# A change to a kernel

A Trainium2 kernel in raw Bass. Each change is traced through the code before it is run; then its result is given, and at the end why.

## The inputs

The reference program's inputs, by name, type and shape:

~~~text
x: float32 [12500, 128]
src: int32 [200000]
dst: int32 [200000]
edge_attr_64: float32 [200000, 64]
edge_weight1: float32 [200000, 1]
L0_gnn_u: float32 [8, 32]
L0_gnn_W1a: float32 [192, 128]
L0_gnn_b1a: float32 [128]
L0_gnn_W1b: float32 [128, 128]
L0_gnn_b1b: float32 [128]
L0_gnn_W2a: float32 [256, 128]
L0_gnn_b2a: float32 [128]
L0_gnn_W2b: float32 [128, 128]
L0_gnn_b2b: float32 [128]
L1_gnn_lin0_w: float32 [128, 128]
L1_gnn_lin0_b: float32 [128]
L1_gnn_lin1_w: float32 [128, 128]
L1_gnn_lin1_b: float32 [128]
L1_gnn_conv_w: float32 [3, 128, 128]
L1_gnn_conv_b: float32 [3, 128]
L1_gnn_bn_gamma: float32 [3, 128]
L1_gnn_bn_beta: float32 [3, 128]
L1_gnn_bn_mean: float32 [3, 128]
L1_gnn_bn_var: float32 [3, 128]
~~~

## The kernel

This version passes the check below. Parts that the changes do not touch are left out, as marked.

~~~python
from contextlib import ExitStack
import numpy as np
import concourse.bass as bass
from concourse import mybir
ALU = mybir.AluOpType
ACT = mybir.ActivationFunctionType
AXX = mybir.AxisListType.X
F32 = mybir.dt.float32
I32 = mybir.dt.int32
P = 128
FEATURES = 128
EDGE_FEATURES = 64
TILES = 8
EDGES = TILES * P
HALF = TILES // 2
CHUNK = 512
QUARTERS = CHUNK // P
WINDOW = 2 * P
TABLES = 4
LATER = 1024.0
EPS = 1e-5
LAYERS = 3
RING = 4
def sizes(nodes, edges):
    chunks = -(-(nodes + 1 + WINDOW) // CHUNK)
    supers = -(-edges // EDGES)
    return (chunks + chunks % 2) * CHUNK, supers + -supers % RING
def build(nc, nodes, edges, ins, out):
    NP, SUPERS = sizes(nodes, edges)
    NCHUNK = NP // CHUNK
    ROWW = FEATURES + 1
    TROWS = NP + P
    p_table = nc.dram_tensor("p_table", [NP, FEATURES], F32, kind="Internal").ap()
    g_table = nc.dram_tensor("g_table", [NP, FEATURES], F32, kind="Internal").ap()
    x1_rows = nc.dram_tensor("x1_rows", [NP, FEATURES], F32, kind="Internal").ap()
# ... lines 36 to 43 stand in the diff
        ones = sb("ones", [P, P])
        later = sb("later", [P, P])
        iota_w = sb("iota_w", [P, WINDOW])
        part2 = sb("part2", [P, 2])
        spare = sb("spare", [P, 1])
        eps = sb("eps", [P, 1])
# ... lines 50 to 55 left out
        lin0 = sb("lin0", [P, FEATURES])
        lin1 = sb("lin1", [P, FEATURES])
        conv = sb("conv", [P, LAYERS, FEATURES])
        b1a_r = sb("b1a_r", [P, FEATURES])
        b1b_r = sb("b1b_r", [P, FEATURES])
        b2b_r = sb("b2b_r", [P, FEATURES])
        lin1b_r = sb("lin1b_r", [P, FEATURES])
        cols = sb("cols", [P, 2 + 5 * LAYERS])
        bn_s = sb("bn_s", [P, LAYERS])
        bn_b = sb("bn_b", [P, LAYERS])
        bn_t = sb("bn_t", [P, LAYERS])
        bn_d = sb("bn_d", [P, LAYERS])
        first_i = sb("first_i", [1, SUPERS], I32)
        first = sb("first", [P, SUPERS], I32)
        starts = sb("starts", [P, NP // WINDOW])
        wide = sb("wide", [P, 1], I32)
        setup(nc, locals(), ins, p_table, sums, NP, NCHUNK, TROWS)
        find_wide(nc, locals(), ins, SUPERS)
# ... lines 74 to 86 stand in the diff
    rows = [(t["b1b_r"], "b1b"), (t["b2b_r"], "b2b"), (t["lin1b_r"], "lin1_b")]
    squares = [(t["w1e"], ins["W1a"][FEATURES:, :]), (t["w1b"], ins["W1b"]),
               (t["w2x"], ins["W2a"][0:FEATURES, :]), (t["w2g"], ins["W2a"][FEATURES:, :]),
               (t["w2b"], ins["W2b"]), (t["lin0"], ins["lin0_w"]), (t["lin1"], ins["lin1_w"])]
    flat = TROWS * (FEATURES + 1) // P
    with ExitStack() as ctx:
        xc = ctx.enter_context(nc.sbuf_tensor("xc", [P, 2, CHUNK], F32))
        pr = ctx.enter_context(nc.sbuf_tensor("pr", [P, 2, QUARTERS, FEATURES], F32))
        ps = [ctx.enter_context(nc.psum_tensor(f"ps{b}", [P, QUARTERS, FEATURES], F32)) for b in range(2)]
        sem = lambda name: ctx.enter_context(nc.semaphore(name))
        weights_in, rest_in = sem("weights_in"), sem("rest_in")
        x_in = [sem(f"x_in{b}") for b in range(2)]
        stored = [sem(f"p_stored{b}") for b in range(2)]
        zeroed, cleared = sem("zeroed"), sem("cleared")
        made, multiplied, biased = sem("made"), sem("multiplied"), sem("biased")
# ... lines 102 to 183 left out
            nc.vector.tensor_tensor(t["bn_b"][:, :], t["bn_d"][:, :], beta, ALU.add)
# ... lines 185 to 198 left out
def find_wide(nc, t, ins, SUPERS):
    with ExitStack() as ctx:
        def sb(name, shape, dt=F32):
            return ctx.enter_context(nc.sbuf_tensor(name, shape, dt))
# ... lines 203 to 214 left out
            nc.vector.tensor_tensor(place[:, :, :], dst_c[:, :, :], t["first"][:, :].unsqueeze(2).to_broadcast([P, SUPERS, TILES]),
                                    ALU.subtract).then_inc(steps, 1)
# ... lines 217 to 237 left out
def visits(eng, wide, n, slot, windows, carrier):
    if not wide:
        yield n, slot, None
        return
    eng.sem_inc(carrier, 1)
    with eng.Fori(0, windows // 2) as v:
        for s in range(2):
            yield n * windows + v * 2 + s, s, v * 2 + s
def message_pass(nc, t, ins, p_table, sums, SUPERS):
# ... lines 247 to 252 stand in the diff
        src_b = sb("src_b", [P, 2, TILES, P], I32)
        dst_b = sb("dst_b", [P, 2, EDGES], I32)
        src_c = sb("src_c", [P, 2, TILES], I32)
        attr = sb("attr", [EDGE_FEATURES, 2, EDGES])
        window = sb("window", [P, 2, 2, FEATURES])
# ... lines 258 to 266 left out
        total = sb("total", [P, 2, TILES, FEATURES + 1])
        target = sb("target", [P, 2, TILES], I32)
        ps_rows = [ctx.enter_context(nc.psum_tensor(f"ps_rows{h}", [P, HALF, FEATURES], F32)) for h in range(2)]
        ps_total = [ctx.enter_context(nc.psum_tensor(f"ps_total{h}", [P, HALF, FEATURES], F32)) for h in range(2)]
        ps_degree = ctx.enter_context(nc.psum_tensor("ps_degree", [P, WINDOW], F32))
        sem = lambda name: ctx.enter_context(nc.semaphore(name))
        index_in = [sem(f"index_in{b}") for b in range(2)]
        attr_in = [sem(f"attr_in{b}") for b in range(2)]
        window_in = [sem(f"window_in{b}") for b in range(2)]
        index_free, attr_free, visited = sem("index_free"), sem("attr_free"), sem("visited")
        nodes_ready, picks_ready, degree_ready = sem("nodes_ready"), sem("picks_ready"), sem("degree_ready")
        degree_summed, degree_added = sem("degree_summed"), sem("degree_added")
# ... lines 279 to 285 stand in the diff
        @block.sync
        def _(sp):
            def program(wide):
                with sp.Fori(0, SUPERS // 2) as i:
                    for b in range(2):
                        n = i * 2 + b
                        sp.wait_ge(index_free, n + 1)
                        sp.dma_start(dst_b[:, b, :], ins["dst_flat"][:, bass.ds(n * EDGES, EDGES)].to_broadcast([P, EDGES])).then_inc(index_in[b], 16)
# ... lines 294 to 410 left out
        def _(act):
            def program(wide):
                with act.Fori(0, SUPERS // 2) as i:
                    for b in range(2):
                        n = i * 2 + b
                        for h in range(2):
                            last = (n + 1) * WINDOWS - 1 if wide else n
# ... lines 418 to 423 left out
            act.sem_inc(rows_ready, 2)
            act.sem_inc(total_ready, 2)
            each_way(act, t, program)
        @block.gpsimd
        def _(pool):
            pool.sem_inc(total_free, 1)
            for k in range(TABLES):
                pool.dma_start(sums[k][NP + P - 1:, 0:1], ones[0:1, 0:1]).then_inc(added[k], 16)
# ... lines 432 to 448 stand in the diff
                pool.wait_ge(added[k], SUPERS * (16 * TILES // TABLES) + 16)
def degree_roots(nc, dinv):
    with ExitStack() as ctx:
        rooted = ctx.enter_context(nc.semaphore("rooted"))
        block = ctx.enter_context(nc.Block())
        @block.scalar
        def _(act):
            nc.scalar.activation(dinv[:, :], dinv[:, :], ACT.Sqrt, bias=1.0).then_inc(rooted, 1)
        @block.vector
# ... lines 458 to 614 stand in the diff
    dve.wait_ge(stat, c * QUARTERS + QUARTERS)
    dve.sem_inc(stat_seen, 1)
    for q in range(QUARTERS):
        nc.vector.bn_aggr(moments[:, q, :], stats[:, q, :]).then_inc(mom, 1)
    dve.wait_ge(mom, c * QUARTERS + QUARTERS)
# ... lines 620 to 626 stand in the diff
            "dst_in": [sem(f"dst_in{b}") for b in range(2)], "rows_in": [sem(f"rows_in{r}") for r in range(RING)]}
def convolve(nc, t, ins, g_table, SUPERS, layer, sems):
# ... lines 629 to 634 stand in the diff
        src_c, dst_c = sb("gsrc", [P, RING, TILES], I32), sb("gdst", [P, 2, TILES], I32)
        place = sb("place", [P, 2, TILES])
        pick = sb("gpick", [P, 2, TILES, WINDOW])
        rows = sb("grows", [P, RING, TILES, FEATURES])
        ps = [ctx.enter_context(nc.psum_tensor(f"gps{layer}_{b}", [P, WINDOW], F32)) for b in range(2)]
# ... lines 640 to 646 stand in the diff
        def _(sp):
            with sp.Fori(0, SUPERS // RING) as i:
                for r in range(RING):
                    n = i * RING + r + done
                    at = bass.ds((i * RING + r) * TILES, TILES)
                    sp.wait_ge(rows_used, n + 1)
                    sp.dma_start(src_c[:, r, :], ins["src_cols"][:, at]).then_inc(src_in[r], 16)
# ... lines 654 to 656 left out
        def _(pool):
# ... lines 658 to 695 left out
        def _(pe):
            def program(wide):
                with pe.Fori(0, SUPERS // RING) as i:
                    for r in range(RING):
# ... lines 700 to 702 left out
                        for m, s, w in visits(pe, wide, n, b, WINDOWS, carrier):
                            pe.wait_ge(picked, m + 1)
                            pe.wait_ge(added, m + 1)
                            for q in range(TILES):
                                last = nc.tensor.matmul(ps[s][:, :], rows[:, r, q, :], pick[:, s, q, :], start=(q == 0), stop=(q == TILES - 1))
# ... lines 708 to 711 left out
            if layer == 0:
                pe.sem_inc(summed, 2)
                pe.sem_inc(rows_used, RING)
                pe.sem_inc(added, 2)
            each_way(pe, t, program)
def project_semaphores(sem):
    return {**{x: sem(x + "_p") for x in "scaled h_ready hs_ready projected g_ready acc_ready".split()},
            "g_stored": [sem(f"g_stored_p{b}") for b in range(2)]}
# ... lines 720 to 725 stand in the diff
        t_c, h_c, hs_c, g_rows = sb("t_c", [P, 2, CHUNK]), sb("h_c", [P, 2, CHUNK]), sb("hs_c", [P, 2, CHUNK]), sb("g_rows", [P, 2] + spread[1:])
        pr = [ctx.enter_context(nc.psum_tensor(f"pr{layer}_{b}", spread, F32)) for b in range(2)]
        pc = [ctx.enter_context(nc.psum_tensor(f"pc{layer}_{b}", [P, CHUNK], F32)) for b in range(2)]
        scaled, h_ready, hs_ready, projected, g_ready, acc_ready, g_stored = (
            sems[x] for x in "scaled h_ready hs_ready projected g_ready acc_ready g_stored".split())
        done = layer * NCHUNK
# ... lines 732 to 863 stand in the diff
    from concourse.bass_utils import run_bass_kernel_spmd
    a = {k: np.asarray(v) for k, v in inputs.items()}
    nodes, edges = a["x"].shape[0], a["src"].shape[0]
    NP, SUPERS = sizes(nodes, edges)
    EP = SUPERS * EDGES
    def padded(v, rows, fill=0):
        return np.concatenate([v, np.full((rows - v.shape[0],) + v.shape[1:], fill, v.dtype)])
# ... lines 871 to 883 left out
    ins = {k[3:]: nc.dram_tensor(k, v.shape, mybir.dt.from_np(v.dtype), kind="ExternalInput").ap() for k, v in arrays.items()}
# ... lines 885 to 888 left out
~~~

## The check

Each version is built for the chip and then run in the instruction-level simulator with its race detector on. The run must end, and the outputs must be finite and agree with the reference within bounds. A version can fail by a data race, a semaphore race, a deadlock, NaN or inf, wrong values, a read of memory that it has not written, or a refusal by the build. The simulator fills memory that was never written with NaN and refuses most reads of bytes that still belong to an earlier tile.

## Change 1, to the kernel above

~~~diff
--- before.py
+++ after.py
@@ -36,8 +36,10 @@
     sums = [nc.dram_tensor(f"sums{k}", [TROWS, ROWW], F32, kind="Internal").ap() for k in range(TABLES)]
     whole = ExitStack()
     with whole:
-        def sb(name, shape, dt=F32, ctx=whole):
-            return ctx.enter_context(nc.sbuf_tensor(name, shape, dt))
+        def sb(name, shape, dt=F32):
+            return whole.enter_context(nc.sbuf_tensor(name, shape, dt))
+        sem = lambda name: whole.enter_context(nc.semaphore(name))
+        carrier = sem("carrier")
         acc = sb("acc", [P, NP])
         dinv = sb("dinv", [P, NP])
         ident = sb("ident", [P, P])
@@ -74,13 +76,12 @@
         message_pass(nc, locals(), ins, p_table, sums, SUPERS)
         degree_roots(nc, dinv)
         update_nodes(nc, locals(), ins, sums, x1_rows, g_table, NCHUNK)
-        sem = lambda name: whole.enter_context(nc.semaphore(name))
         convolve_sems, project_sems = convolve_semaphores(sem), project_semaphores(sem)
         for layer in range(LAYERS):
             convolve(nc, locals(), ins, g_table, SUPERS, layer, convolve_sems)
             if layer + 1 < LAYERS:
                 project(nc, locals(), g_table, NCHUNK, layer, project_sems)
-        finish(nc, locals(), x1_rows, out, nodes, NCHUNK)
+        finish(nc, locals(), x1_rows, out, NCHUNK)
 def setup(nc, t, ins, p_table, sums, NP, NCHUNK, TROWS):
     acc, dinv, ident, ones, later = t["acc"], t["dinv"], t["ident"], t["ones"], t["later"]
     w1x, b1a_r = t["w1x"], t["b1a_r"]
@@ -247,6 +248,7 @@
     dinv, ident, ones, w1e = t["dinv"], t["ident"], t["ones"], t["w1e"]
     NP = dinv.shape[1]
     WINDOWS = NP // WINDOW
+    carrier = t["carrier"]
     with ExitStack() as ctx:
         def sb(name, shape, dt=F32):
             return ctx.enter_context(nc.sbuf_tensor(name, shape, dt))
@@ -279,7 +281,7 @@
         same_ready, marked_ready, steps = sem("same_ready"), sem("marked_ready"), sem("steps")
         target_ready = sem("target_ready")
         rows_ready, total_done, total_ready = (sem(x) for x in ("rows_ready", "total_done", "total_ready"))
-        total_free, issued, carrier = sem("total_free"), sem("issued"), sem("carrier")
+        total_free, issued = sem("total_free"), sem("issued")
         added = [sem(f"added{k}") for k in range(TABLES)]
         CREDIT = 4
         block = ctx.enter_context(nc.Block())
@@ -432,17 +434,13 @@
             with pool.Fori(0, SUPERS // 2) as i:
                 for b in range(2):
                     n = i * 2 + b
-                    for k in range(TABLES):
-                        pool.wait_ge(added[k], n * (16 * TILES // TABLES) + 16)
-                    pool.sem_inc(total_free, 1)
                     pool.wait_ge(target_ready, n + 1)
-                    pool.wait_ge(total_ready, n * 2 + 4)
-                    pool.sem_inc(issued, 1)
                     for q in range(TILES):
                         k = q % TABLES
-                        if q >= TABLES:
-                            pool.wait_ge(added[k], (n * (TILES // TABLES) + q // TABLES) * 16 + 16)
-                            pool.sem_inc(issued, 1)
+                        if q % HALF == 0:
+                            pool.wait_ge(total_ready, n * 2 + q // HALF + 3)
+                        pool.wait_ge(added[k], (n * (TILES // TABLES) + q // TABLES) * 16 + 16)
+                        pool.sem_inc(total_free if q == TABLES - 1 else issued, 1)
                         pool.indirect_dma_start(sums[k], bass.IndirectOffsetOnAxis(ap=target[:, b, q:q + 1], axis=0),
                                                 total[:, b, q, :], None, compute_op=ALU.add).then_inc(added[k], 16)
             for k in range(TABLES):
@@ -458,157 +456,236 @@
         def _(dve):
             dve.wait_ge(rooted, 1)
             nc.vector.reciprocal(dinv[:, :], dinv[:, :])
+def pipeline(eng, chunks, depth, step):
+    def at(k, slot, first, end):
+        def live(d):
+            if (first and k < d) or (end and k - d >= chunks):
+                return None
+            return k - d, (slot - d) % 2, (k - d - (slot - d) % 2) // 2
+        return live
+    for k in range(depth):
+        step(k, at(k, k % 2, True, False))
+    if chunks > depth:
+        with eng.Fori(0, (chunks - depth) // 2) as i:
+            for slot in range(2):
+                k = i * 2 + slot + depth
+                step(k, at(k, slot, False, False))
+    for k in range(chunks, chunks + depth):
+        step(k, at(k, k % 2, False, True))
 def update_nodes(nc, t, ins, sums, x1_rows, g_table, NCHUNK):
     ident, dinv, acc = t["ident"], t["dinv"], t["acc"]
     b2a, lin0_b = t["cols"][:, 0:1], t["cols"][:, 1:2]
     spread = [P, QUARTERS, FEATURES]
+    carrier = t["carrier"]
     with ExitStack() as ctx:
         def sb(name, shape, dt=F32):
             return ctx.enter_context(nc.sbuf_tensor(name, shape, dt))
         part = sb("part", [P, 2, TABLES, QUARTERS, FEATURES + 1])
         x_cols, x_rows = sb("x_cols", [P, 2, CHUNK]), sb("x_rows", [P, 2] + spread[1:])
-        total01, total23, total = (sb(x, [P, QUARTERS, FEATURES + 1]) for x in ("total01", "total23", "total_n"))
-        x_bias = sb("x_bias", spread)
+        total01, total23 = sb("total01", [P, QUARTERS, FEATURES + 1]), sb("total23", [P, QUARTERS, FEATURES + 1])
+        total = sb("total_n", [P, 2, QUARTERS, FEATURES + 1])
+        x_bias = sb("x_bias", [P, 2] + spread[1:])
         count = sb("count", [P, 3, QUARTERS])
-        scale_d, some_d = sb("scale_d", spread), sb("some_d", spread)
+        scale_d, some_d = sb("scale_d", [P, 2] + spread[1:]), sb("some_d", [P, 2] + spread[1:])
         mean_c, agg_c, mid_c, x1_c, h_c, hs_c = (sb(x, [P, CHUNK]) for x in ("mean_c", "agg_c", "mid_c", "x1_c", "h_c", "hs_c"))
-        res, x1 = sb("res", spread), sb("x1", spread)
-        g_rows = sb("g_rows", spread)
-        stats, moments, dev, inv = norm_tiles(sb)
-        pa = ctx.enter_context(nc.psum_tensor("pa", spread, F32))
-        pb = ctx.enter_context(nc.psum_tensor("pb", spread, F32))
-        pc = ctx.enter_context(nc.psum_tensor("pc", spread, F32))
+        res, x1 = sb("res", spread), sb("x1", [P, 2] + spread[1:])
+        g_rows = sb("g_rows", [P, 2] + spread[1:])
+        stats, moments, dev, inv, shift = norm_tiles(sb)
+        pa, pb, pt, pl, pc, pd = (ctx.enter_context(nc.psum_tensor(x, spread, F32)) for x in ("pa", "pb", "pt", "pl", "pc", "pd"))
         flat = lambda ps: ps[:, :, :].rearrange("p q n -> p (q n)")
         sem = lambda name: ctx.enter_context(nc.semaphore(name))
-        in_ = [sem(f"node_in{b}") for b in range(2)]
-        (slots_free, pair01, pair23, biased, summed, clipped, inverted, diagonals, meaned, mean_ready, agged, agg_ready,
-         mixed, mid_ready, outed, res_ready, stat, stat_seen, mom, dev_ready, inv_ready, x1_ready, turned, x1c_ready, lined, h_ready,
-         hs_ready, projected, g_ready, acc_ready) = (sem(x) for x in (
-            "slots_free pair01 pair23 biased summed clipped inverted diagonals meaned mean_ready agged agg_ready mixed "
-            "mid_ready outed res_ready stat stat_seen mom dev_ready inv_ready x1_ready turned x1c_ready lined h_ready hs_ready "
-            "projected g_ready acc_ready").split())
-        x1_stored, g_stored = sem("x1_stored"), sem("g_stored")
+        part_in, x_in, x1_stored, g_stored = ([sem(f"{x}{b}") for b in range(2)] for x in ("part_in", "nx_in", "x1_stored", "g_stored"))
+        (pair01, pair23, biased, summed, clipped, inverted, diagonals, meaned, mean_ready, agged, agg_ready,
+         mixed, mid_ready, outed, res_ready, stat, stat_seen, mom, dev_ready, inv_ready, shift_ready, x1_ready, turned, x1c_ready,
+         lined, h_ready, hs_ready, projected, g_ready, acc_ready) = (sem(x) for x in (
+            "pair01 pair23 biased summed clipped inverted diagonals meaned mean_ready agged agg_ready mixed "
+            "mid_ready outed res_ready stat stat_seen mom dev_ready inv_ready shift_ready x1_ready turned x1c_ready lined h_ready "
+            "hs_ready projected g_ready acc_ready").split())
         block = ctx.enter_context(nc.Block())
         @block.sync
         def _(sp):
-            with sp.Fori(0, NCHUNK // 2) as i:
-                for b in range(2):
-                    c = i * 2 + b
+            def step(k, live):
+                if live(0):
+                    c, b, _ = live(0)
                     at = bass.ds(c * CHUNK, CHUNK)
-                    sp.wait_ge(slots_free, c + 1)
-                    for k in range(TABLES):
-                        sp.dma_start(part[:, b, k, :, :], sums[k][at, :].rearrange("(q p) n -> p q n", p=P)).then_inc(in_[b], 16)
-                    sp.dma_start(x_cols[:, b, :], ins["xT"][:, at]).then_inc(in_[b], 16)
-                    sp.dma_start(x_rows[:, b, :, :], ins["x"][at, :].rearrange("(q p) n -> p q n", p=P)).then_inc(in_[b], 16)
+                    sp.wait_ge(summed, c + 1)
+                    sp.wait_ge(pair23, c + 1)
+                    for j in range(TABLES):
+                        sp.dma_start(part[:, b, j, :, :], sums[j][at, :].rearrange("(q p) n -> p q n", p=P)).then_inc(part_in[b], 16)
+                    sp.wait_ge(mid_ready, c + 1)
+                    sp.wait_ge(biased, c + 1)
+                    sp.dma_start(x_cols[:, b, :], ins["xT"][:, at]).then_inc(x_in[b], 16)
+                    sp.dma_start(x_rows[:, b, :, :], ins["x"][at, :].rearrange("(q p) n -> p q n", p=P)).then_inc(x_in[b], 16)
+                if live(3):
+                    c, b, _ = live(3)
+                    sp.wait_ge(g_ready, c + 2)
+                    sp.sem_inc(carrier, 1)
+                    sp.dma_start(g_table[bass.ds(c * CHUNK, CHUNK), :].rearrange("(q p) n -> p q n", p=P),
+                                 g_rows[:, b, :, :]).then_inc(g_stored[b], 16)
+            pipeline(sp, NCHUNK, 4, step)
+            for b in range(2):
+                sp.wait_ge(g_stored[b], NCHUNK // 2 * 16 + 16)
         @block.gpsimd
         def _(pool):
-            with pool.Fori(0, NCHUNK // 2) as i:
-                for b in range(2):
-                    c = i * 2 + b
-                    pool.wait_ge(in_[b], (i + 1) * 96)
-                    pool.wait_ge(slots_free, c + 2)
+            def step(k, live):
+                if live(0):
+                    c, b, used = live(0)
+                    pool.wait_ge(part_in[b], used * 16 * TABLES + 16 * TABLES)
+                    pool.wait_ge(summed, c + 2)
                     nc.gpsimd.tensor_tensor(total23[:, :, :], part[:, b, 2, :, :], part[:, b, 3, :, :], ALU.add).then_inc(pair23, 1)
-                    nc.gpsimd.tensor_tensor(x_bias[:, :, :], x_rows[:, b, :, :], t["b2b_r"][:, :].unsqueeze(1).to_broadcast(spread),
+                    pool.wait_ge(x_in[b], used * 32 + 32)
+                    pool.wait_ge(res_ready, c + 1)
+                    nc.gpsimd.tensor_tensor(x_bias[:, b, :, :], x_rows[:, b, :, :], t["b2b_r"][:, :].unsqueeze(1).to_broadcast(spread),
                                             ALU.add).then_inc(biased, 1)
+            pool.sem_inc(pair23, 2)
+            pool.sem_inc(biased, 2)
+            pipeline(pool, NCHUNK, 4, step)
         @block.vector
         def _(dve):
-            dve.sem_inc(slots_free, 2)
-            with dve.Fori(0, NCHUNK // 2) as i:
-                for b in range(2):
-                    c = i * 2 + b
-                    dve.wait_ge(in_[b], (i + 1) * 96)
+            def step(k, live):
+                if live(2):
+                    c, b, _ = live(2)
+                    dve.wait_ge(res_ready, c + 3)
+                    norm_moments(nc, dve, c, res, stats, moments, stat, stat_seen, mom)
+                if live(0):
+                    c, b, used = live(0)
+                    dve.wait_ge(part_in[b], used * 16 * TABLES + 16 * TABLES)
                     nc.vector.tensor_tensor(total01[:, :, :], part[:, b, 0, :, :], part[:, b, 1, :, :], ALU.add).then_inc(pair01, 1)
                     dve.wait_ge(pair01, c + 1)
-                    dve.wait_ge(pair23, c + 1)
-                    nc.vector.tensor_tensor(total[:, :, :], total01[:, :, :], total23[:, :, :], ALU.add).then_inc(summed, 1)
-                    dve.wait_ge(summed, c + 1)
-                    nc.vector.tensor_scalar(count[:, 0, :], total[:, :, FEATURES], 1.0, None, ALU.max).then_inc(clipped, 1)
-                    nc.vector.tensor_scalar(count[:, 2, :], total[:, :, FEATURES], 1.0, None, ALU.min).then_inc(clipped, 1)
+                    dve.wait_ge(pair23, c + 3)
+                    dve.wait_ge(agg_ready, c + 1)
+                    nc.vector.tensor_tensor(total[:, b, :, :], total01[:, :, :], total23[:, :, :], ALU.add).then_inc(summed, 1)
+                    dve.wait_ge(summed, c + 3)
+                    nc.vector.tensor_scalar(count[:, 0, :], total[:, b, :, FEATURES], 1.0, None, ALU.max).then_inc(clipped, 1)
+                    nc.vector.tensor_scalar(count[:, 2, :], total[:, b, :, FEATURES], 1.0, None, ALU.min).then_inc(clipped, 1)
                     dve.wait_ge(clipped, c * 2 + 2)
                     nc.vector.reciprocal(count[:, 1, :], count[:, 0, :]).then_inc(inverted, 1)
                     dve.wait_ge(inverted, c + 1)
                     for tile, j in ((scale_d, 1), (some_d, 2)):
-                        nc.vector.tensor_tensor(tile[:, :, :], ident[:, :].unsqueeze(1).to_broadcast(spread),
+                        nc.vector.tensor_tensor(tile[:, b, :, :], ident[:, :].unsqueeze(1).to_broadcast(spread),
                                                 count[:, j, :].unsqueeze(2).to_broadcast(spread), ALU.mult).then_inc(diagonals, 1)
-                    dve.wait_ge(outed, c + 1)
-                    dve.wait_ge(biased, c + 1)
-                    nc.vector.tensor_tensor(res[:, :, :], pb[:, :, :], x_bias[:, :, :], ALU.add).then_inc(res_ready, 1)
-                    dve.wait_ge(res_ready, c + 1)
-                    norm_moments(nc, dve, c, res, stats, moments, stat, stat_seen, mom)
+                if live(3):
+                    c, b, _ = live(3)
+                    dve.wait_ge(h_ready, c + 1)
+                    nc.vector.tensor_tensor(hs_c[:, :], h_c[:, :], dinv[:, bass.ds(c * CHUNK, CHUNK)], ALU.mult).then_inc(hs_ready, 1)
+                if live(2):
+                    c, b, used = live(2)
                     dve.wait_ge(dev_ready, c + 1)
                     nc.vector.reciprocal(inv[:, :], dev[:, :]).then_inc(inv_ready, 1)
                     dve.wait_ge(inv_ready, c + 1)
-                    dve.wait_ge(x1_stored, c * 16 + 16)
+                    dve.wait_ge(x1_stored[b], used * 16 + 16)
+                    dve.wait_ge(x1c_ready, c + 1)
                     for q in range(QUARTERS):
-                        nc.vector.tensor_scalar(x1[:, q, :], res[:, q, :], moments[:, q, 0:1], inv[:, q:q + 1],
+                        nc.vector.tensor_scalar(x1[:, b, q, :], res[:, q, :], moments[:, q, 0:1], inv[:, q:q + 1],
                                                 ALU.subtract, ALU.mult).then_inc(x1_ready, 1)
-                    dve.wait_ge(h_ready, c + 1)
-                    nc.vector.tensor_tensor(hs_c[:, :], h_c[:, :], dinv[:, bass.ds(c * CHUNK, CHUNK)], ALU.mult).then_inc(hs_ready, 1)
+                if live(3):
+                    c, b, _ = live(3)
                     dve.wait_ge(projected, c + 1)
-                    nc.vector.tensor_scalar(acc[:, bass.ds(c * CHUNK, CHUNK)], flat(pb), 0.0, None, ALU.add).then_inc(acc_ready, 1)
-                    dve.wait_ge(acc_ready, c + 1)
-                    dve.sem_inc(slots_free, 1)
+                    nc.vector.tensor_scalar(acc[:, bass.ds(c * CHUNK, CHUNK)], flat(pd), 0.0, None, ALU.add).then_inc(acc_ready, 1)
+                if live(1):
+                    c, b, _ = live(1)
+                    dve.wait_ge(outed, c + 1)
+                    dve.wait_ge(biased, c + 3)
+                    dve.wait_ge(x1_ready, c * QUARTERS + 1)
+                    nc.vector.tensor_tensor(res[:, :, :], pb[:, :, :], x_bias[:, b, :, :], ALU.add).then_inc(res_ready, 1)
+            dve.sem_inc(summed, 2)
+            dve.sem_inc(res_ready, 2)
+            dve.sem_inc(acc_ready, 1)
+            dve.sem_inc(x1_ready, 1)
+            pipeline(dve, NCHUNK, 4, step)
         @block.tensor
         def _(pe):
-            with pe.Fori(0, NCHUNK // 2) as i:
-                for b in range(2):
-                    c = i * 2 + b
+            def step(k, live):
+                if live(1):
+                    c, b, _ = live(1)
                     pe.wait_ge(diagonals, c * 2 + 2)
                     for q in range(QUARTERS):
-                        last = nc.tensor.matmul(pa[:, q, :], total[:, q, 0:FEATURES], scale_d[:, q, :], start=True, stop=True)
+                        last = nc.tensor.matmul(pa[:, q, :], total[:, b, q, 0:FEATURES], scale_d[:, b, q, :], start=True, stop=True)
                     last.then_inc(meaned, 1)
+                if live(3):
+                    c, _, _ = live(3)
+                    pe.wait_ge(x1c_ready, c + 3)
+                    nc.tensor.matmul(flat(pl), t["lin0"][:, :], x1_c[:, :], start=True, stop=True).then_inc(lined, 1)
+                if live(1):
+                    c, b, _ = live(1)
                     pe.wait_ge(mean_ready, c + 1)
-                    pe.wait_ge(slots_free, c + 2)
+                    pe.wait_ge(res_ready, c + 2)
                     for q in range(QUARTERS):
                         nc.tensor.matmul(pb[:, q, :], t["w1b"][:, :], mean_c[:, q * P:(q + 1) * P], start=True, stop=False)
-                        last = nc.tensor.matmul(pb[:, q, :], t["b1b_r"][:, :], some_d[:, q, :], start=False, stop=True)
+                        last = nc.tensor.matmul(pb[:, q, :], t["b1b_r"][:, :], some_d[:, b, q, :], start=False, stop=True)
                     last.then_inc(agged, 1)
-                    pe.wait_ge(agg_ready, c + 1)
+                if live(3):
+                    c, _, _ = live(3)
+                    pe.wait_ge(hs_ready, c + 1)
+                    pe.wait_ge(g_ready, c + 1)
+                    pe.wait_ge(acc_ready, c + 1)
+                    project_chunk(nc, t["conv"][:, 0, :], hs_c[:, :], pc, flat(pd)).then_inc(projected, 1)
+                if live(1):
+                    c, b, used = live(1)
+                    pe.wait_ge(agg_ready, c + 3)
+                    pe.wait_ge(x_in[b], used * 32 + 32)
                     nc.tensor.matmul(flat(pa), t["w2x"][:, :], x_cols[:, b, :], start=True, stop=False)
                     nc.tensor.matmul(flat(pa), t["w2g"][:, :], agg_c[:, :], start=False, stop=True).then_inc(mixed, 1)
-                    pe.wait_ge(mid_ready, c + 1)
+                if live(2):
+                    c, b, _ = live(2)
+                    pe.wait_ge(x1_ready, c * QUARTERS + QUARTERS + 1)
+                    pe.wait_ge(x1c_ready, c + 2)
+                    for q in range(QUARTERS):
+                        last = nc.tensor.transpose(pt[:, q, :], x1[:, b, q, :], ident[:, :])
+                    last.then_inc(turned, 1)
+                if live(1):
+                    c, _, _ = live(1)
+                    pe.wait_ge(mid_ready, c + 3)
                     for q in range(QUARTERS):
                         last = nc.tensor.matmul(pb[:, q, :], mid_c[:, q * P:(q + 1) * P], t["w2b"][:, :], start=True, stop=True)
                     last.then_inc(outed, 1)
-                    pe.wait_ge(x1_ready, c * QUARTERS + QUARTERS)
-                    for q in range(QUARTERS):
-                        last = nc.tensor.transpose(pa[:, q, :], x1[:, q, :], ident[:, :])
-                    last.then_inc(turned, 1)
-                    pe.wait_ge(x1c_ready, c + 1)
-                    nc.tensor.matmul(flat(pb), t["lin0"][:, :], x1_c[:, :], start=True, stop=True).then_inc(lined, 1)
-                    pe.wait_ge(hs_ready, c + 1)
-                    project_chunk(nc, t["conv"][:, 0, :], hs_c, pc, flat(pb)).then_inc(projected, 1)
+            pipeline(pe, NCHUNK, 4, step)
         @block.scalar
         def _(act):
-            act.sem_inc(x1_stored, 16)
-            act.sem_inc(g_stored, 16)
-            with act.Fori(0, NCHUNK // 2) as i:
-                for b in range(2):
-                    c = i * 2 + b
-                    at = bass.ds(c * CHUNK, CHUNK)
+            def step(k, live):
+                if live(1):
+                    c, _, _ = live(1)
                     act.wait_ge(meaned, c + 1)
                     nc.scalar.activation(mean_c[:, :], flat(pa), ACT.Copy).then_inc(mean_ready, 1)
+                if live(2):
+                    c, _, _ = live(2)
+                    act.wait_ge(mom, c * QUARTERS + QUARTERS)
+                    nc.scalar.activation(dev[:, :], moments[:, :, 1], ACT.Sqrt, bias=t["eps"][:, 0:1]).then_inc(dev_ready, 1)
+                if live(3):
+                    c, _, _ = live(3)
+                    act.wait_ge(lined, c + 1)
+                    nc.scalar.activation(h_c[:, :], flat(pl), ACT.Relu, bias=lin0_b).then_inc(h_ready, 1)
+                if live(1):
+                    c, b, used = live(1)
                     act.wait_ge(agged, c + 1)
                     nc.scalar.activation(agg_c[:, :], flat(pb), ACT.Copy).then_inc(agg_ready, 1)
                     act.wait_ge(mixed, c + 1)
                     nc.scalar.activation(mid_c[:, :], flat(pa), ACT.Relu, bias=b2a).then_inc(mid_ready, 1)
-                    act.wait_ge(mom, c * QUARTERS + QUARTERS)
-                    nc.scalar.activation(dev[:, :], moments[:, :, 1], ACT.Sqrt, bias=t["eps"][:, 0:1]).then_inc(dev_ready, 1)
-                    act.wait_ge(x1_ready, c * QUARTERS + QUARTERS)
-                    act.dma_start(x1_rows[at, :].rearrange("(q p) n -> p q n", p=P), x1[:, :, :]).then_inc(x1_stored, 16)
+                if live(3):
+                    c, b, used = live(3)
+                    act.wait_ge(projected, c + 1)
+                    act.wait_ge(g_stored[b], used * 16 + 16)
+                    nc.scalar.activation(g_rows[:, b, :, :], pc[:, :, :], ACT.Copy).then_inc(g_ready, 1)
+                if live(2):
+                    c, b, _ = live(2)
+                    act.wait_ge(x1_ready, c * QUARTERS + QUARTERS + 1)
+                    act.dma_start(x1_rows[bass.ds(c * CHUNK, CHUNK), :].rearrange("(q p) n -> p q n", p=P),
+                                  x1[:, b, :, :]).then_inc(x1_stored[b], 16)
                     act.wait_ge(turned, c + 1)
-                    nc.scalar.activation(x1_c[:, :], flat(pa), ACT.Copy).then_inc(x1c_ready, 1)
-                    act.wait_ge(lined, c + 1)
-                    nc.scalar.activation(h_c[:, :], flat(pb), ACT.Relu, bias=lin0_b).then_inc(h_ready, 1)
-                    act.wait_ge(projected, c + 1)
-                    act.wait_ge(g_stored, c * 16 + 16)
-                    nc.scalar.activation(g_rows[:, :, :], pc[:, :, :], ACT.Copy).then_inc(g_ready, 1)
-                    act.wait_ge(g_ready, c + 1)
-                    act.dma_start(g_table[at, :].rearrange("(q p) n -> p q n", p=P), g_rows[:, :, :]).then_inc(g_stored, 16)
-            act.wait_ge(x1_stored, NCHUNK * 16 + 16)
-            act.wait_ge(g_stored, NCHUNK * 16 + 16)
+                    nc.scalar.activation(x1_c[:, :], flat(pt), ACT.Copy).then_inc(x1c_ready, 1)
+            act.sem_inc(mid_ready, 2)
+            act.sem_inc(agg_ready, 2)
+            act.sem_inc(x1c_ready, 2)
+            act.sem_inc(g_ready, 1)
+            for b in range(2):
+                act.sem_inc(x1_stored[b], 16)
+                act.sem_inc(g_stored[b], 16)
+            pipeline(act, NCHUNK, 4, step)
+            for b in range(2):
+                act.wait_ge(x1_stored[b], NCHUNK // 2 * 16 + 16)
 def norm_tiles(sb):
-    return (sb("stats", [P, QUARTERS, 6]), sb("moments", [P, QUARTERS, 2]), sb("dev", [P, QUARTERS]), sb("inv", [P, QUARTERS]))
+    return (sb("stats", [P, QUARTERS, 6]), sb("moments", [P, QUARTERS, 2]), sb("dev", [P, QUARTERS]), sb("inv", [P, QUARTERS]),
+            sb("shift", [P, QUARTERS]))
 def norm_moments(nc, dve, c, res, stats, moments, stat, stat_seen, mom):
     for q in range(QUARTERS):
         nc.vector.bn_stats(stats[:, q, :], res[:, q, :]).then_inc(stat, 1)
@@ -620,7 +697,7 @@
 def project_chunk(nc, weights, hs_c, ps_rows, ps_cols):
     for q in range(QUARTERS):
         nc.tensor.matmul(ps_rows[:, q, :], hs_c[:, q * P:(q + 1) * P], weights, start=True, stop=True)
-    return nc.tensor.matmul(ps_cols, weights, hs_c[:, :], start=True, stop=True)
+    return nc.tensor.matmul(ps_cols, weights, hs_c, start=True, stop=True)
 def convolve_semaphores(sem):
     one = "dst_free rows_used placed picked acc_added summed gathers_issued"
     return {**{x: sem(x) for x in one.split()}, "src_in": [sem(f"src_in{r}") for r in range(RING)],
@@ -629,6 +706,7 @@
     acc = t["acc"]
     NP = acc.shape[1]
     WINDOWS = NP // WINDOW
+    carrier = t["carrier"]
     with ExitStack() as ctx:
         def sb(name, shape, dt=F32):
             return ctx.enter_context(nc.sbuf_tensor(f"{name}{layer}", shape, dt))
@@ -640,7 +718,6 @@
         src_in, dst_in, rows_in = sems["src_in"], sems["dst_in"], sems["rows_in"]
         dst_free, rows_used, placed, picked, added, summed, issued = (
             sems[x] for x in "dst_free rows_used placed picked acc_added summed gathers_issued".split())
-        carrier = issued
         done = layer * SUPERS
         block = ctx.enter_context(nc.Block())
         @block.sync
@@ -720,6 +797,7 @@
 def project(nc, t, g_table, NCHUNK, layer, sems):
     acc, dinv = t["acc"], t["dinv"]
     spread = [P, QUARTERS, FEATURES]
+    carrier = t["carrier"]
     with ExitStack() as ctx:
         def sb(name, shape, dt=F32):
             return ctx.enter_context(nc.sbuf_tensor(f"{name}_p{layer}", shape, dt))
@@ -732,132 +810,176 @@
         block = ctx.enter_context(nc.Block())
         @block.vector
         def _(dve):
+            def step(k, live):
+                if live(0):
+                    c, b, _ = live(0)
+                    at = bass.ds(c * CHUNK, CHUNK)
+                    dve.wait_ge(h_ready, c + done + 1)
+                    nc.vector.tensor_tensor(t_c[:, b, :], acc[:, at], dinv[:, at], ALU.mult).then_inc(scaled, 1)
+                if live(1):
+                    c, b, _ = live(1)
+                    dve.wait_ge(h_ready, c + done + 3)
+                    dve.wait_ge(projected, c + done + 1)
+                    nc.vector.tensor_tensor(hs_c[:, b, :], h_c[:, b, :], dinv[:, bass.ds(c * CHUNK, CHUNK)], ALU.mult).then_inc(hs_ready, 1)
+                if live(2):
+                    c, b, _ = live(2)
+                    dve.wait_ge(projected, c + done + 3)
+                    nc.vector.tensor_scalar(acc[:, bass.ds(c * CHUNK, CHUNK)], pc[b][:, :], 0.0, None, ALU.add).then_inc(acc_ready, 1)
             if layer == 0:
                 dve.sem_inc(acc_ready, 2)
-            with dve.Fori(0, NCHUNK // 2) as i:
-                for b in range(2):
-                    c = i * 2 + b + done
-                    at = bass.ds((i * 2 + b) * CHUNK, CHUNK)
-                    dve.wait_ge(hs_ready, c + 1)
-                    nc.vector.tensor_tensor(t_c[:, b, :], acc[:, at], dinv[:, at], ALU.mult).then_inc(scaled, 1)
-                    dve.wait_ge(h_ready, c + 1)
-                    nc.vector.tensor_tensor(hs_c[:, b, :], h_c[:, b, :], dinv[:, at], ALU.mult).then_inc(hs_ready, 1)
-                    dve.wait_ge(projected, c + 1)
-                    nc.vector.tensor_scalar(acc[:, at], pc[b][:, :], 0.0, None, ALU.add).then_inc(acc_ready, 1)
+                dve.sem_inc(hs_ready, 2)
+            pipeline(dve, NCHUNK, 2, step)
         @block.scalar
         def _(act):
-            if layer == 0:
-                act.sem_inc(hs_ready, 1)
-                act.sem_inc(g_stored[0], 16)
-                act.sem_inc(g_stored[1], 16)
-            with act.Fori(0, NCHUNK // 2) as i:
-                for b in range(2):
-                    c = i * 2 + b + done
-                    act.wait_ge(scaled, c + 1)
+            def step(k, live):
+                if live(0):
+                    c, b, _ = live(0)
+                    act.wait_ge(scaled, c + done + 1)
+                    act.wait_ge(hs_ready, c + done + 1)
                     nc.scalar.activation(h_c[:, b, :], t_c[:, b, :], ACT.Relu, bias=t["bn_b"][:, layer:layer + 1],
                                          scale=t["bn_s"][:, layer:layer + 1]).then_inc(h_ready, 1)
-                    act.wait_ge(projected, c + 1)
-                    act.wait_ge(g_stored[b], (i + done // 2 + 1) * 16)
+                if live(2):
+                    c, b, used = live(2)
+                    act.wait_ge(projected, c + done + 3)
+                    act.wait_ge(g_stored[b], (used + done // 2) * 16 + 16)
                     nc.scalar.activation(g_rows[:, b, :, :], pr[b][:, :, :], ACT.Copy).then_inc(g_ready, 1)
+            if layer == 0:
+                act.sem_inc(h_ready, 2)
+                act.sem_inc(g_ready, 2)
+                for b in range(2):
+                    act.sem_inc(g_stored[b], 16)
+            pipeline(act, NCHUNK, 2, step)
         @block.tensor
         def _(pe):
-            with pe.Fori(0, NCHUNK // 2) as i:
-                for b in range(2):
-                    c = i * 2 + b + done
-                    pe.wait_ge(hs_ready, c + 2)
-                    pe.wait_ge(acc_ready, c + 1)
-                    for q in range(QUARTERS):
-                        nc.tensor.matmul(pr[b][:, q, :], hs_c[:, b, q * P:(q + 1) * P], t["conv"][:, layer + 1, :], start=True, stop=True)
-                    nc.tensor.matmul(pc[b][:, :], t["conv"][:, layer + 1, :], hs_c[:, b, :], start=True, stop=True).then_inc(projected, 1)
+            def step(k, live):
+                if live(1):
+                    c, b, _ = live(1)
+                    pe.wait_ge(hs_ready, c + done + 3)
+                    pe.wait_ge(acc_ready, c + done + 1)
+                    pe.wait_ge(g_ready, c + done + 1)
+                    project_chunk(nc, t["conv"][:, layer + 1, :], hs_c[:, b, :], pr[b], pc[b][:, :]).then_inc(projected, 1)
+            if layer == 0:
+                pe.sem_inc(projected, 2)
+            pipeline(pe, NCHUNK, 2, step)
         @block.sync
         def _(sp):
-            with sp.Fori(0, NCHUNK // 2) as i:
-                for b in range(2):
-                    c = i * 2 + b + done
-                    sp.wait_ge(g_ready, c + 1)
-                    sp.dma_start(g_table[bass.ds((i * 2 + b) * CHUNK, CHUNK), :].rearrange("(q p) n -> p q n", p=P), g_rows[:, b, :, :]).then_inc(g_stored[b], 16)
+            def step(k, live):
+                if live(2):
+                    c, b, _ = live(2)
+                    sp.wait_ge(g_ready, c + done + 3)
+                    sp.sem_inc(carrier, 1)
+                    sp.dma_start(g_table[bass.ds(c * CHUNK, CHUNK), :].rearrange("(q p) n -> p q n", p=P), g_rows[:, b, :, :]).then_inc(g_stored[b], 16)
+            pipeline(sp, NCHUNK, 2, step)
             for b in range(2):
                 sp.wait_ge(g_stored[b], (done + NCHUNK) // 2 * 16 + 16)
-def finish(nc, t, x1_rows, out, nodes, NCHUNK):
+def finish(nc, t, x1_rows, out, NCHUNK):
     acc, dinv = t["acc"], t["dinv"]
     spread = [P, QUARTERS, FEATURES]
     layer = LAYERS - 1
+    carrier = t["carrier"]
     with ExitStack() as ctx:
         def sb(name, shape, dt=F32):
             return ctx.enter_context(nc.sbuf_tensor(f"{name}_f", shape, dt))
-        t_c, h_c = sb("t_c", [P, CHUNK]), sb("h_c", [P, CHUNK])
-        x1, x1_bias = sb("x1", [P, 2] + spread[1:]), sb("x1_bias", spread)
-        res, y = sb("res", spread), sb("y", [P, 2] + spread[1:])
-        stats, moments, dev, inv = norm_tiles(sb)
-        ps = ctx.enter_context(nc.psum_tensor("ps_f", spread, F32))
+        t_c, h_c = sb("t_c", [P, 2, CHUNK]), sb("h_c", [P, 2, CHUNK])
+        x1, x1_bias = sb("x1", [P, 2] + spread[1:]), sb("x1_bias", [P, 2] + spread[1:])
+        res, y = sb("res", [P, 2] + spread[1:]), sb("y", [P, 2] + spread[1:])
+        stats, moments, dev, inv, shift = norm_tiles(sb)
+        ps = [ctx.enter_context(nc.psum_tensor(f"ps_f{b}", spread, F32)) for b in range(2)]
         sem = lambda name: ctx.enter_context(nc.semaphore(f"{name}_f"))
         x1_in = [sem(f"x1_in{b}") for b in range(2)]
         stored = [sem(f"stored{b}") for b in range(2)]
-        scaled, h_ready, biased, lined, res_ready, stat, stat_seen, mom, dev_ready, inv_ready, y_ready = (
-            sem(x) for x in "scaled h_ready biased lined res_ready stat stat_seen mom dev_ready inv_ready y_ready".split())
+        scaled, h_ready, biased, lined, res_ready, stat, stat_seen, mom, dev_ready, inv_ready, shift_ready, y_ready = (
+            sem(x) for x in "scaled h_ready biased lined res_ready stat stat_seen mom dev_ready inv_ready shift_ready y_ready".split())
         block = ctx.enter_context(nc.Block())
         @block.sync
         def _(sp):
-            with sp.Fori(0, NCHUNK // 2) as i:
-                for b in range(2):
-                    c = i * 2 + b
+            def step(k, live):
+                if live(0):
+                    c, b, _ = live(0)
                     sp.wait_ge(biased, c + 1)
                     sp.dma_start(x1[:, b, :, :], x1_rows[bass.ds(c * CHUNK, CHUNK), :].rearrange("(q p) n -> p q n", p=P)).then_inc(x1_in[b], 16)
+                if live(2):
+                    c, b, _ = live(2)
+                    sp.wait_ge(y_ready, c * QUARTERS + QUARTERS + 1)
+                    sp.sem_inc(carrier, 1)
+                    sp.dma_start(out[bass.ds(c * CHUNK, CHUNK), :].rearrange("(q p) n -> p q n", p=P), y[:, b, :, :]).then_inc(stored[b], 16)
+            pipeline(sp, NCHUNK, 2, step)
+            for b in range(2):
+                sp.wait_ge(stored[b], NCHUNK // 2 * 16 + 16)
         @block.gpsimd
         def _(pool):
+            def step(k, live):
+                if live(0):
+                    c, b, used = live(0)
+                    at = bass.ds(c * CHUNK, CHUNK)
+                    pool.wait_ge(h_ready, c + 1)
+                    nc.gpsimd.tensor_tensor(t_c[:, b, :], acc[:, at], dinv[:, at], ALU.mult).then_inc(scaled, 1)
+                    pool.wait_ge(x1_in[b], used * 16 + 16)
+                    pool.wait_ge(res_ready, c + 1)
+                    nc.gpsimd.tensor_tensor(x1_bias[:, b, :, :], x1[:, b, :, :], t["lin1b_r"][:, :].unsqueeze(1).to_broadcast(spread),
+                                            ALU.add).then_inc(biased, 1)
             pool.sem_inc(biased, 2)
-            pool.sem_inc(res_ready, 1)
-            with pool.Fori(0, NCHUNK // 2) as i:
-                for b in range(2):
-                    c = i * 2 + b
-                    pool.wait_ge(x1_in[b], (i + 1) * 16)
-                    pool.wait_ge(res_ready, c + 1)
-                    nc.gpsimd.tensor_tensor(x1_bias[:, :, :], x1[:, b, :, :], t["lin1b_r"][:, :].unsqueeze(1).to_broadcast(spread),
-                                            ALU.add).then_inc(biased, 1)
+            pipeline(pool, NCHUNK, 2, step)
         @block.vector
         def _(dve):
-            with dve.Fori(0, NCHUNK // 2) as i:
-                for b in range(2):
-                    c = i * 2 + b
-                    at = bass.ds(c * CHUNK, CHUNK)
-                    nc.vector.tensor_tensor(t_c[:, :], acc[:, at], dinv[:, at], ALU.mult).then_inc(scaled, 1)
-                    dve.wait_ge(lined, c + 1)
-                    dve.wait_ge(biased, c + 3)
-                    nc.vector.tensor_tensor(res[:, :, :], ps[:, :, :], x1_bias[:, :, :], ALU.add).then_inc(res_ready, 1)
-                    dve.wait_ge(res_ready, c + 2)
-                    norm_moments(nc, dve, c, res, stats, moments, stat, stat_seen, mom)
+            def step(k, live):
+                if live(2):
+                    c, b, _ = live(2)
                     dve.wait_ge(dev_ready, c + 1)
                     nc.vector.reciprocal(inv[:, :], dev[:, :]).then_inc(inv_ready, 1)
                     dve.wait_ge(inv_ready, c + 1)
-                    dve.wait_ge(stored[b], (i + 1) * 16)
-                    for q in range(QUARTERS):
-                        nc.vector.tensor_scalar(y[:, b, q, :], res[:, q, :], moments[:, q, 0:1], inv[:, q:q + 1],
-                                                ALU.subtract, ALU.mult).then_inc(y_ready, 1)
+                    dve.wait_ge(y_ready, c * QUARTERS + 1)
+                    nc.vector.scalar_tensor_tensor(out=shift[:, :], in0=moments[:, :, 0], scalar=-1.0, in1=inv[:, :],
+                                                   op0=ALU.mult, op1=ALU.mult).then_inc(shift_ready, 1)
+                if live(1):
+                    c, b, _ = live(1)
+                    dve.wait_ge(lined, c + 1)
+                    dve.wait_ge(biased, c + 3)
+                    dve.wait_ge(y_ready, c * QUARTERS - QUARTERS + 1) if not isinstance(c, int) or c > 1 else None
+                    nc.vector.tensor_tensor(res[:, b, :, :], ps[b][:, :, :], x1_bias[:, b, :, :], ALU.add).then_inc(res_ready, 1)
+                    dve.wait_ge(res_ready, c + 3)
+                    if not isinstance(c, int) or c > 0:
+                        dve.wait_ge(shift_ready, c)
+                    norm_moments(nc, dve, c, res[:, b, :, :], stats, moments, stat, stat_seen, mom)
+            dve.sem_inc(res_ready, 2)
+            pipeline(dve, NCHUNK, 2, step)
         @block.tensor
         def _(pe):
-            with pe.Fori(0, NCHUNK) as c:
-                pe.wait_ge(h_ready, c + 1)
-                pe.wait_ge(res_ready, c + 1)
-                for q in range(QUARTERS):
-                    last = nc.tensor.matmul(ps[:, q, :], h_c[:, q * P:(q + 1) * P], t["lin1"][:, :], start=True, stop=True)
-                last.then_inc(lined, 1)
+            def step(k, live):
+                if live(0):
+                    c, b, _ = live(0)
+                    pe.wait_ge(h_ready, c + 3)
+                    pe.wait_ge(res_ready, c + 1)
+                    for q in range(QUARTERS):
+                        last = nc.tensor.matmul(ps[b][:, q, :], h_c[:, b, q * P:(q + 1) * P], t["lin1"][:, :], start=True, stop=True)
+                    last.then_inc(lined, 1)
+            pipeline(pe, NCHUNK, 2, step)
         @block.scalar
         def _(act):
-            act.sem_inc(stored[0], 16)
-            act.sem_inc(stored[1], 16)
-            full = nodes // CHUNK
-            with act.Fori(0, NCHUNK // 2) as i:
-                for b in range(2):
-                    c = i * 2 + b
+            def step(k, live):
+                if live(0):
+                    c, b, _ = live(0)
                     act.wait_ge(scaled, c + 1)
-                    nc.scalar.activation(h_c[:, :], t_c[:, :], ACT.Relu, bias=t["bn_b"][:, layer:layer + 1],
+                    if not isinstance(c, int) or c > 1:
+                        act.wait_ge(lined, c - 1)
+                    nc.scalar.activation(h_c[:, b, :], t_c[:, b, :], ACT.Relu, bias=t["bn_b"][:, layer:layer + 1],
                                          scale=t["bn_s"][:, layer:layer + 1]).then_inc(h_ready, 1)
+                if live(1):
+                    c, _, _ = live(1)
                     act.wait_ge(mom, c * QUARTERS + QUARTERS)
                     nc.scalar.activation(dev[:, :], moments[:, :, 1], ACT.Sqrt, bias=t["eps"][:, 0:1]).then_inc(dev_ready, 1)
-                    act.wait_ge(y_ready, c * QUARTERS + QUARTERS)
-                    act.dma_start(out[bass.ds(c * CHUNK, CHUNK), :].rearrange("(q p) n -> p q n", p=P), y[:, b, :, :]).then_inc(stored[b], 16)
+                if live(2):
+                    c, b, used = live(2)
+                    act.wait_ge(shift_ready, c + 1)
+                    act.wait_ge(stored[b], used * 16 + 16)
+                    for q in range(QUARTERS):
+                        nc.scalar.activation(y[:, b, q, :], res[:, b, q, :], ACT.Identity, bias=shift[:, q:q + 1],
+                                             scale=inv[:, q:q + 1]).then_inc(y_ready, 1)
+            act.sem_inc(h_ready, 2)
+            act.sem_inc(y_ready, 1)
             for b in range(2):
-                act.wait_ge(stored[b], NCHUNK // 2 * 16 + 16)
+                act.sem_inc(stored[b], 16)
+            pipeline(act, NCHUNK, 2, step)
 _L0, _L1 = "L0_gnn_", "L1_gnn_"
 def kernel(**inputs):
     import concourse.bacc as bacc
~~~

### Trace

1. Inventory, in diff order.
- build: `carrier` becomes one whole-kernel semaphore and `finish` loses `nodes`.
- message_pass: the local `carrier` goes. The pool loop changes its waits on `total_ready` and `added`, and its increments of `total_free` and `issued`.
- New helper `pipeline`.
- update_nodes is rewritten at depth 4. `total`, `x_bias`, `scale_d`, `some_d`, `x1` and `g_rows` get two slots, there are six PSUM tensors, and the seeds change.
- norm_tiles gains `shift`. `project_chunk` takes a ready access pattern.
- convolve: `carrier` is no longer `issued`.
- project is rewritten at depth 2.
- finish is rewritten at depth 2. `t_c`, `h_c`, `x1_bias`, `res` and `ps` get two slots. `inv`, `shift`, `dev`, `stats` and `moments` stay single, and y moves to ScalarE.

2. message_pass pool, super n. Does `total_free` still mean that super n-1 has left `total`? It is raised at q=3, after waits on `added[0..3]` at `n*2*16+16`. Those counts cover the seed plus both transfers per table of every super before n. The increment therefore has the same meaning but comes after super n's own `total_ready` for half 0 (2n+3, with seed 2). A producer of super n+1 that needs value n+2 gets it at super n, without needing its own data. The producer's wait lies in lines left out, so nothing further is claimed. Half 1 waits 2n+4 at q=4, which matches.

3. `pipeline(eng, chunks, 4, step)` with, say, chunks=8: prologue k=0..3, loop k=4..7, epilogue k=8..11. `live(d)` gives k-d, slot (slot-d)%2, and used=(c-slot)/2. Check k=5, d=3: c=2, slot (1-3)%2=0, used 1. Correct. With d=1 in the loop at k=4: slot (0-1)%2=1, c=3, used 1. Correct. A chunk count of 2 would break depth 4, but 12500 nodes give 26.

4. update_nodes, loads and total. SP load c waits `summed >= c+1` with seed 2, so total(c-2) is done. `pair23 >= c+1`, `mid_ready >= c+1` and `biased >= c+1` release the rest of the slot. Pool's total23 waits `summed >= c+2`, so total(c-1) has been taken. DVE writes `total[b]` after `agg_ready >= c+1`, hence after agg(c-2), which follows PE's reads of total, scale_d and some_d. The x_bias rewrite waits `res_ready >= c+1`, hence res(c-2). These close.

5. update_nodes PSUM. pa(c) is rewritten after PE's own earlier wait `mid_ready, c+3` for c-1. pb(c) waits `res_ready >= c+2`, so res(c-1) is done. pt waits `x1c_ready >= c+2`. pl is covered because PE waited hs(c-1) before lin0(c). pc and pd wait `g_ready` and `acc_ready` at c+1 with seed 1. Six 2 KiB banks fit in eight.

6. Does any engine in update_nodes wait on a later step? At k=5, DVE needs agg(3), h(2), dev(3), projected(2) and outed(4). PE supplies mean(4), lin0(2), agged(4), project(2), mixed(4), transpose(3), outed(4). ACT's order is mean(4), dev(3), h(2), agg(4), mid(4), g(2), x1c(3). DVE runs norm(3) first, total(5), hs(2), x1(3), acc(2), res(4). Every need points to something earlier in that order, so there is no cycle.

7. The single tiles there. `inv(c)` is rewritten after x1(c-1), whose completion DVE waited on through `x1_ready, c*QUARTERS+1` before res(c). `count` is rewritten at chunk c after the diagonals(c-1) reads on the same engine. No wait on diagonals(c-1) lies between: only agg(c-2) and outed(c-2) are known. The Trainium skill does not say that such a write-after-read on VectorE needs a semaphore (its VectorE page measures stale read-after-write), so this stays a weak suspicion.

8. project, with done=0. h(c) waits `hs_ready >= c+1` with seed 2, so hs(c-2) has read that slot. hs(c) waits `projected >= c+1`. PE waits `acc_ready` and `g_ready` at c+1 with seed 2, which frees pc[b] and pr[b]. g_rows waits its own `g_stored[b]`: 16, 16, 32 and so on, with seed 16. For layer 1 the counts shift by NCHUNK and the slot counts by NCHUNK//2, consistently.

9. finish, two-slot tiles. `res[:, b]` for chunk c waits `y_ready >= 4c-3`. With seed 1, that is y(c-2) done. h_c waits `lined >= c-1`, so the matmul of c-2 is done. ps[b] is guarded by `res_ready >= c+1`. `moments` for c waits `shift_ready >= c`; shift(c-1) follows dev(c-1). These close.

10. finish, single `inv`. The writer is DVE, live(2):
`dve.wait_ge(dev_ready, c + 1)`
`nc.vector.reciprocal(inv[:, :], dev[:, :])`
and only afterwards `dve.wait_ge(y_ready, c * QUARTERS + 1)`.
The reader is ACT, live(2): `scale=inv[:, q:q + 1]` for y. Is reciprocal(c) held until y(c-1) has read inv?

11. Trip with c=1. ACT at k=2 runs live(0) h(2), live(1) dev(1), then live(2) y(0). dev(1) raises `dev_ready` to 2 before y(0) is issued. DVE at k=2 runs reciprocal(0), shift(0), res(1), norm(1). Its y_ready wait for res(1) is 4-4+1=1, met by the seed. At k=3, DVE waits `dev_ready >= 2`, which dev(1) alone meets, and writes inv for chunk 1. The wait that would cover them, `y_ready >= 5`, stands after the reciprocal and guards only `shift`.

12. Can another chain supply the order? Before reciprocal(1), DVE waits on `lined >= 2`, `biased >= 4`, `res_ready >= 4`, `shift_ready >= 1`, `mom` and `inv_ready >= 1`. lined(1) comes from h(1), issued at ACT step 1. biased(1) comes from pool, x1_in and res_ready. None passes through y(0), which ends only in `y_ready` values 2 to 5. `stored[b]` is waited by ACT, not by DVE. No path exists.

13. Middle trip c=5: dev(5) precedes y(4) in ACT's step 6, and reciprocal(5) needs only dev_ready 6. y(4) reads inv unordered with it. The last trip, c=NCHUNK-1, is the same in the epilogue. ScalarE and VectorE are independent engines joined only by semaphores, as the Trainium skill's architecture page says. `shift` is safe, since its write waits `y_ready >= 4c+1`.

14. Other finish counts: SP output waits `y_ready >= 4c+5`, right with seed 1. Pool t_c waits `h_ready >= c+1` with seed 2. Nothing there stalls: y(0) needs shift(0), which needs only the seed.

15. Weighing. No cycle and no unwritten read was found in the printed lines. The unordered pair on `inv` in finish exists on every schedule, from chunk 1 onward. The schedule also tends toward overlap, since dev(c) immediately precedes y(c-1) on ACT. Scaling by the wrong chunk's inverse would follow, but the race detector should report the access first. The `count` reuse, if it is judged at all, belongs to the same class. The forecast is a data race.

Verdict before the run: it fails with a data race (chance of passing: 6 in 100).

### Result

The version failed with a data race.

~~~text
RaceCondition: Single-core race (core 0)
WRITE(inv_f) without proper synchronization with prior op READ(inv_f) which is Activation instruction #1130, but this WRITE is only synchronized with Activation instructions through #1129.
Prior Instruction I-6416 : ACT Activation wait:S[stored0_f]>=R[Activation_tmp_6413] out=[dt.float32@y_f_set:[[1024, 128], [1, 128]]] in=[dt.float32@res_f_set:[[1024, 128], [1, 128]], dt.float32@shift_f_set:[[4, 128], [1, 1]], dt.float32@inv_f_set:[[4, 128], [1, 1]], 0] func=ActivationFunctionType.Identity  update:S[y_ready_f]++1
Current Instruction I-6271 : DVE Reciprocal wait:S[dev_ready_f]>=R[DVE_tmp_6243] out=[dt.float32@inv_f_set:[[4, 128], [1, 4]]] in=[dt.float32@dev_f_set:[[4, 128], [1, 4]]]  update:S[inv_ready_f]++1
~~~

## Trying a fix

Steps 10 to 13 found this. ACT #1129 is the dev activation that `dev_ready` covers; #1130, I-6416, is the following slot-0 y activation, still reading `inv_f` when Reciprocal I-6271 overwrites it. The repair tried here puts the existing `y_ready` wait before that Reciprocal.

~~~diff
--- before.py
+++ after.py
@@ -927,7 +927,7 @@
                     c, b, _ = live(2)
                     dve.wait_ge(dev_ready, c + 1)
+                    dve.wait_ge(y_ready, c * QUARTERS + 1)
                     nc.vector.reciprocal(inv[:, :], dev[:, :]).then_inc(inv_ready, 1)
                     dve.wait_ge(inv_ready, c + 1)
-                    dve.wait_ge(y_ready, c * QUARTERS + 1)
                     nc.vector.scalar_tensor_tensor(out=shift[:, :], in0=moments[:, :, 0], scalar=-1.0, in1=inv[:, :],
                                                    op0=ALU.mult, op1=ALU.mult).then_inc(shift_ready, 1)
~~~

With seed 1, `y_ready >= 4c+1` means that all four activations of y(c-1) have finished, so both `inv` and `shift` are free. No cycle arises: y(c-1) needs only shift(c-1) and its `stored` slot, both from earlier work. The count and memory stay the same. The remaining risk is a second fault in the rest of `finish` or wrong values that the stop hid; the other printed single tiles there appear ordered. Chance of passing: 87 in 100.

The patched version passed the check.

The run confirms that the patch cures the fault: reciprocal(c) now starts after y(c-1), at the cost of that overlap, where two `inv` slots could keep it. The check asked for no other change. Correction: "needs only shift(c-1) and its `stored` slot" is false, since y(c-1) is also queued behind ScalarE's h(c+1) and dev(c); h(c+1) needs nothing from reciprocal(c), and norm(c), which dev(c) needs, comes before reciprocal(c), so no cycle follows. The words "still reading" say more than the message, which shows only that the read and the write were not ordered. The patched version was not run on a chip.

## Why change 1 failed

The deciding rule, from the Trainium skill's architecture page, is that engines run in parallel and only semaphores order them. Before the change, VectorE read `inv` itself, and ScalarE waited `y_ready, c * QUARTERS + QUARTERS` before its next Sqrt, which gated the next reciprocal. A chip could scale chunk c-1 with chunk c's inverse; no run on a chip shows it.

The trace in hindsight. The forecast was right. Steps 10 to 12 decided it.

Step 14 is false in "needs shift(0), which needs only the seed": shift(0) also waits `dev_ready` 1 and `inv_ready` 1; only its `y_ready` wait is met by the seed.

The doubt in step 7 about `count`, written again on VectorE with no wait on `diagonals`, is in the patched version too, and the check did not object. The printed waits answer it. Step 7 is wrong that only agg(c-2) and outed(c-2) are known there: before `count` is rewritten, VectorE waits `pair01, c + 1` and `summed, c + 3`, which its own later instructions for chunk c raise, queued behind diagonals(c-1). The write therefore comes after those reads, and step 15 is wrong to put `count` in the same class as `inv`. Step 2 left the producer's wait to left-out lines.

To carry over. When a read of a reused tile or slot moves to another engine, check that a wait which covers that read, directly or through another engine, stands before the write of that very tile, not only before a neighbouring tile's write.
